# A change to a kernel

A Trainium2 kernel in raw Bass. Each change is traced through the code before it is run; then its result is given, and at the end why.

## The inputs

From the reference program:

~~~python
kernel_name = 'mk_conv_preact_d2_conv_nchw512_r2_f55387'
~~~

The reference program's inputs, by name, type and shape:

~~~text
x: float32 [16, 256, 32, 32]
L0_conv_conv_w: float32 [64, 256, 1, 1]
L0_conv_conv_b: float32 [64]
L0_conv_conv_k_w: float32 [1, 2, 1, 1]
L0_conv_conv_k_b: float32 [1]
L0_conv_conv_k2_w: float32 [1, 2, 1, 1]
L0_conv_conv_k2_b: float32 [1]
L0_conv_conv_kernel_w: float32 [25, 1, 1, 1]
L0_conv_conv_kernel_b: float32 [25]
L0_conv_conv_kernel2_w: float32 [9, 1, 1, 1]
L0_conv_conv_kernel2_b: float32 [9]
L0_conv_adap_bias: float32 [64]
L0_conv_atrous_bias: float32 [64]
L0_conv_fuse_w: float32 [256, 128, 1, 1]
L0_conv_fuse_b: float32 [256]
L1_conv_Wq: float32 [256, 256]
L1_conv_Wkv: float32 [512, 256]
L1_conv_Wout_w: float32 [256, 256]
L1_conv_Wout_b: float32 [256]
L1_conv_rel_h: float32 [31, 16]
L1_conv_rel_w: float32 [31, 16]
~~~

## The kernel

This version passes the check below.

~~~python
from contextlib import ExitStack
import numpy as np
import concourse.bass as bass
from concourse import mybir
F32 = mybir.dt.float32
BF16 = mybir.dt.bfloat16
ALU = mybir.AluOpType
ACT = mybir.ActivationFunctionType
AX = mybir.AxisListType
N, C, H, W = 16, 256, 32, 32
HW = H * W
HALF = HW // 2
NC2 = C // 128
CM = 64
GROUP = 8
EPS = 1e-5
BATCH = 4
BATCHES = N // BATCH
PAIRS = N // 2
PITCH = W + 2
PLANE = (H // 2 + 1) * PITCH
RING = 12
CG, NG = 8, 8
DX = 5
SLOTS = 2 * DX
KP = SLOTS * CG
PASSES = 3
KINDS = 4
TERMS = PASSES * KINDS
SPAN = (H // 2 + 2) * PITCH
RUN = SPAN - 2
GSET = 4 * SPAN
GRING, WRING = 3, 3
QUAD = 32
WSET = PASSES * 4 * QUAD
VALS = 2 * 4 * TERMS
WIN = 16
KEYS = WIN * WIN
IN0, IN1 = 8, 24
CHAINS = ((0, 1, 2, 3), (4, 5, 6, 7), (8, 9, 10, 11), (12, 13), (14,), (15,))
CHAIN_OF = {n: b for b, images in enumerate(CHAINS) for n in images}
EARLY = 3
LATE_AT = 3
BY_VECTOR = ((N - 2, 1), (N - 1, 1))
STATS = [4 * (n + 1) for n in range(N - 2)] + [4 * N - 6, 4 * N - 4]
CONST = 128 + 8 + 8
LOADC = 256 + 80 + 8
def build(nc, x, first, loads, fusion, tables, wkv, wout_t, out):
    with ExitStack() as ctx:
        def sb(name, shape, dt=F32):
            return ctx.enter_context(nc.sbuf_tensor(name, shape, dt))
        def pb(name, size):
            return ctx.enter_context(nc.psum_tensor(name, [128, size], F32))
        def sem(name):
            return ctx.enter_context(nc.semaphore(name))
        xs = sb("xs", [128, N * NC2 * HW])
        fc = sb("fc", [128, 2 + RING * PLANE + PITCH + 2])
        gs = sb("gs", [128, GRING * GSET])
        wd = sb("wd", [128, WRING * WSET])
        y = sb("y", [128, HW])
        cst = sb("cst", [128, CONST])
        used = [2 * GSET]
        def early(*shape):
            size = int(np.prod(shape))
            used[0] += size
            ap = gs[:, used[0] - size:used[0]]
            names = "abcde"[:len(shape)]
            return ap.rearrange(f"p ({' '.join(names)}) -> p {' '.join(names)}", **dict(zip(names, shape)))
        wv, wot, ldc, tm, gx = early(512), early(512), early(LOADC), early(5 * 2 * TERMS), early(NG * N)
        bst, sq = early(BATCH, NC2, 2, 6), early(BATCHES * 4)
        gmean, gneg, gvar, rstd, cenx = (early(BATCHES, BATCH, NC2) for _ in range(5))
        gm, gmr = early(NC2, N), early(BATCHES, NC2, BATCH)
        gmat, eye, sel, gmask = cst[:, 0:128], cst[0:KP, 128:136], ldc[0:CM, 256:336], ldc[0:CM, 336:344]
        cw = ldc[:, 0:256].rearrange("p (c m) -> p c m", c=NC2)
        cb, yb, fb, wb, own, other = (cst[:, a:b] for a, b in (
            (136, 137), (137, 138), (138, 140), (140, 142), (142, 143), (143, 144)))
        fw = sb("fw", [128, 2 * C])
        wk, bk, mix_a, mix_c, mix_d = (tm[0:KP, 2 * TERMS * i:2 * TERMS * (i + 1)] for i in range(5))
        awq = sb("awq", [128, 2 * TERMS])
        cwq = sb("cwq", [128, 2 * TERMS])
        dtq = sb("dtq", [128, 2 * TERMS])
        dall = sb("dall", [128, VALS])
        vals = sb("vals", [128, 2 * VALS])
        gr = sb("gr", [128, NG * N])
        gsum = sb("gsum", [128, NG])
        nwb1 = sb("nwb1", [128, NC2])
        nwb2 = sb("nwb2", [128, NC2])
        wbk = sb("wbk", [128, NC2])
        mv = sb("mv", [128, N, NC2, 2])
        fbias = sb("fbias", [128, N])
        acc = sb("acc", [128, N, NC2, 2])
        blk = sb("blk", [128, N * NC2, 3, 3])
        minus_half = sb("minus_half", [128, NC2 * BATCH])
        b6 = sb("b6", [128, 2, 2, 6])
        mvl = sb("mvl", [128, 2, 2])
        at = sb("at", [128, NC2 * C])
        chain = [sb(f"chain{b}", [128, 216]) for b in range(2)]
        def part(b, o, size):
            return chain[b % 2][:, o:o + size]
        cmean, cneg, cvar, crstd, cshift = ([part(b, 8 * i, 8) for b in range(2)] for i in range(5))
        wrow, wsum, cen, gnw, vec = ([part(b, o, n) for b in range(2)]
                                     for o, n in ((40, 48), (88, 32), (120, 32), (152, 32), (184, 32)))
        wlate = sb("wlate", [128, NC2 * BATCH * CM])
        wsc = [t.rearrange("p (c j m) -> p c j m", c=NC2, j=BATCH)
               for t in (y[:, 0:512], y[:, 512:1024], y[:, 0:512], wlate[:, :])]
        junkl = [wd[:, 512 * b:512 * (b + 1)].bitcast(BF16) for b in range(2)]
        junk = sb("junk", [128, HW], BF16)
        py = [pb(f"py{b}", HW) for b in range(2)]
        pf = pb("pf", NC2 * HW)
        s_const = sem("first_constants_loaded")
        s_fw = sem("fusion_weights_loaded")
        s_tm = sem("tap_tables_loaded")
        s_x = [sem(f"x_loaded{n}") for n in range(N + 1)]
        s_attw = sem("attention_weights_loaded")
        s_gs = [sem(f"shifted_copies_loaded{b}") for b in range(GRING)]
        s_dve = sem("dve_step")
        s_pool = sem("pool_step")
        s_half = sem("minus_half_ready")
        s_bias = sem("statistic_biases_ready")
        s_zero = sem("pads_zeroed")
        s_gin = sem("channel_stats_ready")
        s_xs = sem("x_sums_ready")
        s_gout = sem("group_stats_done")
        s_var = sem("variance_ready")
        s_rstd = sem("rstd_ready")
        s_gmr = sem("shift_ready")
        s_wsc = sem("scaled_weights_ready")
        s_pbias = sem("shift_product_done")
        s_fbias = sem("f_bias_ready")
        s_fmm = sem("f_products_done")
        s_fev = sem("f_stored")
        s_gm = sem("pixel_means_ready")
        s_ybias = sem("fusion_bias_product_done")
        s_fb = sem("fusion_bias_ready")
        s_gmm = sem("g_product_done")
        s_gx = sem("g_spread")
        s_rep = sem("g_copied_to_slots")
        s_gall = sem("g_and_d_ready")
        s_wd0 = sem("first_weights_ready")
        s_wd = sem("weights_ready")
        s_taps = sem("taps_done")
        s_ya = sem("first_half_stored")
        s_y = sem("y_ready")
        s_fuse = sem("fusion_done")
        s_res = sem("x1_part_ready")
        s_stat = sem("x1_statistic_done")
        s_statd = sem("x1_statistic_done_by_vector")
        s_blk = sem("block_sums_ready")
        s_atm = sem("attention_product_done")
        s_at = sem("attention_matrix_ready")
        s_grp = sem("x1_group_sums_done")
        s_cvar = sem("x1_variance_ready")
        s_gnw = sem("window_means_ready")
        s_att = sem("inner_vectors_done")
        s_vec = sem("inner_vectors_stored")
        s_inner = sem("inner_blocks_added")
        s_innerd = sem("inner_blocks_added_by_vector")
        s_store = sem("stored")
        def x1(n, c):
            return xs[:, (n * NC2 + c) * HW:(n * NC2 + c + 1) * HW]
        def image(ap):
            return ap.rearrange("p (r c) -> p r c", c=W)
        def channel_values(t):
            return t.rearrange("p (s j q o) -> p s j q o", s=2, j=PASSES, q=4)
        def table(t, s):
            return t[0:KP, TERMS * s:TERMS * (s + 1)].rearrange("p (j o) -> p j o", j=PASSES).unsqueeze(2).to_broadcast(
                [KP, PASSES, 4, KINDS])
        def per_group(ap):
            return ap.unsqueeze(1).unsqueeze(3).to_broadcast([KP, PASSES, 4, KINDS])
        def g_of(n, s):
            return per_group(gr[0:KP, 4 * N * s + n:4 * N * (s + 1):N])
        def diagonals(h, j0, j1):
            return wd[0:KP, h % WRING * WSET + 128 * j0:h % WRING * WSET + 128 * j1].rearrange("p (t m) -> p t m", m=CG)
        def spread(v, h, j0, j1):
            o = 4 * TERMS * (h % 2)
            return v[:, o + 16 * j0:o + 16 * j1].unsqueeze(2).to_broadcast([KP, 16 * (j1 - j0), CG])
        def eyes(j0, j1):
            return eye.unsqueeze(1).to_broadcast([KP, 16 * (j1 - j0), CG])
        def by_parity(ap):
            return ap.rearrange("p (a t w) -> p t a w", t=2, w=W)
        GSUMS, SHIFT, GPIX, GREP, YBIAS = 0, HALF, 3 * HALF, 3 * HALF + 32, 3 * HALF + 160
        def small(b):
            if b >= EARLY:
                return py[(b - EARLY) % 2][:, 0:HALF]
            return py[CHAINS[b][-1] % 2][:, 0:HALF]
        def products(b):
            if b >= EARLY:
                return py[(b - EARLY) % 2][:, HALF:HW]
            return py[(CHAINS[b][-1] + 1) % 2][:, 0:HALF]
        def quad(r):
            return slice(QUAD * r, QUAD * (r + 1))
        LO, HI = slice(0, 64), slice(64, 128)
        x_v = x.rearrange("n (c p) h w -> p (n c) (h w)", p=128)
        out_v = out.rearrange("n (c p) h w -> p (n c) (h w)", p=128)
        def add_inner(engine, n):
            b = CHAIN_OF[n]
            size = len(CHAINS[b])
            v = vec[b % 2][:, 0:8 * size].rearrange("p (c j w) -> p c j w", c=NC2, j=size)
            j = n - CHAINS[b][0]
            for c in range(NC2):
                img = image(x1(n, c))
                for k in range(2):
                    rows = img[:, IN0 + 8 * k:IN0 + 8 * k + 8, IN0:IN1].rearrange("p r (b c) -> p r b c", b=2)
                    vecs = v[:, c, j, 2 * k:2 * k + 2].unsqueeze(1).unsqueeze(3)
                    ins = engine.tensor_tensor(rows, rows, vecs.to_broadcast([128, 8, 2, 8]), ALU.add)
            return ins
        block = ctx.enter_context(nc.Block())
        @block.sync
        def _(sp):
            for n in range(N - 1):
                sp.dma_start(xs[:, n * NC2 * HW:(n + 1) * NC2 * HW].rearrange("p (c f) -> p c f", c=NC2),
                             x_v[:, n * NC2:(n + 1) * NC2, :]).then_inc(s_x[n], 16)
            for c in range(NC2):
                sp.dma_start(x1(N - 1, c), x_v[:, (N - 1) * NC2 + c, :]).then_inc(s_x[N - 1 + c], 16)
            sp.dma_start(wv.rearrange("p (k c) -> p k c", k=2),
                         wkv[C:2 * C, :].rearrange("(k p) c -> p k c", p=128)).then_inc(s_attw, 16)
            sp.dma_start(wot.rearrange("p (k o) -> p k o", k=2),
                         wout_t.rearrange("(k p) o -> p k o", p=128)).then_inc(s_attw, 16)
            sp.wait_ge(s_zero, 3)
            def copies(h):
                n, part_ = h // 2, h % 2
                sp.wait_ge(s_fev, n + 1)
                if h == 2:
                    sp.wait_ge(s_atm, 1)
                    sp.wait_ge(s_wsc, BATCHES)
                if h >= GRING:
                    sp.wait_ge(s_taps, h - GRING + 1)
                for q in range(4):
                    rows = fc[4 * part_ + q:128:NG, n % RING * PLANE:n % RING * PLANE + RUN]
                    step = rows.ap[0][0]
                    src = bass.AP(rows.tensor, rows.offset, [[step, 2 * CG], [1, DX], [1, RUN]])
                    o = h % GRING * GSET + q * SPAN
                    sp.dma_start(gs[0:KP, o:o + RUN], src).then_inc(s_gs[h % GRING], 16)
            def store_rows(n, r0, r1):
                src = xs[:, n * NC2 * HW:(n + 1) * NC2 * HW].rearrange("p (c f) -> p c f", c=NC2)
                sp.dma_start(out_v[:, n * NC2:(n + 1) * NC2, r0 * W:r1 * W],
                             src[:, :, r0 * W:r1 * W]).then_inc(s_store, 16)
            def outer(n):
                sp.wait_ge(s_res, 4 * n + 4)
                store_rows(n, 0, IN0)
                store_rows(n, IN1, H)
            def inner(n):
                if n < N - 2:
                    sp.wait_ge(s_inner, n + 1)
                else:
                    sp.wait_ge(s_innerd, n - (N - 3))
                store_rows(n, IN0, IN1)
            copies(0)
            copies(1)
            sp.dma_start(fw[:, :], fusion).then_inc(s_fw, 16)
            for n in range(1, N):
                copies(2 * n)
                copies(2 * n + 1)
                if n >= 3:
                    outer(n - 3)
                for b, images in enumerate(CHAINS):
                    if n - images[-1] in (5, 6):
                        for m in images[2 * (n - images[-1] - 5):][:2]:
                            inner(m)
            for n in range(N - 3, N):
                outer(n)
            for m in range(CHAINS[2][0], N):
                inner(m)
            sp.wait_ge(s_store, 16 * 3 * N)
        @block.gpsimd
        def _(pool):
            steps = [0]
            def link(ins):
                steps[0] += 1
                ins.then_inc(s_pool, 1)
                pool.wait_ge(s_pool, steps[0])
            pool.memset(minus_half[:, :], -0.5).then_inc(s_half, 1)
            pool.memset(fc[:, 0:2 + RING * PLANE].rearrange("p (r c) -> p r c", c=2)[:, 0::PITCH // 2, :],
                        0.0).then_inc(s_zero, 1)
            pool.memset(fc[:, 2:2 + RING * PLANE].rearrange("p (i f) -> p i f", i=RING)[:, :, 0:W], 0.0).then_inc(s_zero, 1)
            pool.memset(fc[:, 2 + RING * PLANE:], 0.0).then_inc(s_zero, 1)
            pool.wait_ge(s_half, 1)
            pool.wait_ge(s_const, 32)
            for k in range(BATCHES):
                pool.wait_ge(s_var, k + 1)
                pool.tensor_tensor(rstd[:, k].rearrange("p j c -> p (j c)"), gvar[:, k].rearrange("p j c -> p (j c)"),
                                   minus_half[:, :], ALU.pow).then_inc(s_rstd, 1)
                pool.wait_ge(s_rstd, k + 1)
                pool.tensor_tensor(gmr[:, k].rearrange("p c j -> p j c"), gmean[:, k], rstd[:, k],
                                   ALU.mult).then_inc(s_gmr, 1)
                if k == 2:
                    pool.wait_ge(s_fmm, BATCH)
                pool.tensor_tensor(wsc[k], cw[:, :, 0:CM].unsqueeze(2).to_broadcast([128, NC2, BATCH, CM]),
                                   rstd[:, k].rearrange("p j c -> p c j").unsqueeze(3).to_broadcast(
                                       [128, NC2, BATCH, CM]), ALU.mult).then_inc(s_wsc, 1)
            pool.wait_ge(s_gall, 1)
            def weights(n):
                if n == 2:
                    pool.wait_ge(s_wd0, 3)
                v = vals[0:KP, VALS * (n % 2):VALS * (n % 2 + 1)]
                for s in range(2):
                    ins = pool.tensor_tensor(channel_values(v)[:, s], table(awq, s), g_of(n, s), ALU.mult)
                link(ins)
                link(pool.tensor_tensor(v, v, dall[0:KP, :], ALU.add))
                link(pool.tensor_scalar(v, v, 0.0, None, ALU.max))
                for h in (2 * n, 2 * n + 1):
                    if h >= WRING:
                        pool.wait_ge(s_taps, h - WRING + 1)
                    pool.tensor_tensor(diagonals(h, 0, PASSES), spread(v, h, 0, PASSES), eyes(0, PASSES),
                                       ALU.mult).then_inc(s_wd, 1)
            def window_means(b):
                images = CHAINS[b]
                size = len(images)
                jc = NC2 * size
                blocks = blk[:, NC2 * images[0]:NC2 * (images[-1] + 1)]
                rows = wrow[b % 2][:, 0:6 * jc].rearrange("p (m a b) -> p m a b", a=2, b=3)
                sums = wsum[b % 2][:, 0:4 * jc].rearrange("p (m a b) -> p m a b", a=2, b=2)
                shift = cshift[b % 2][:, 0:jc]
                cens = cen[b % 2][:, 0:4 * jc]
                pool.wait_ge(s_cvar, b + 1)
                pool.tensor_tensor(crstd[b % 2][:, 0:jc], cvar[b % 2][:, 0:jc], minus_half[:, 0:jc], ALU.pow)
                pool.tensor_tensor(shift.rearrange("p (j c) -> p j c", c=NC2),
                                   cmean[b % 2][:, 0:jc].rearrange("p (j c) -> p j c", c=NC2),
                                   wbk[:, :].unsqueeze(1).to_broadcast([128, size, NC2]), ALU.add)
                pool.wait_ge(s_blk, images[-1] + 1)
                link(pool.tensor_tensor(rows, blocks[:, :, 0:2, :], blocks[:, :, 1:3, :], ALU.add))
                link(pool.tensor_tensor(sums, rows[:, :, :, 0:2], rows[:, :, :, 1:3], ALU.add))
                link(pool.tensor_tensor(cens.rearrange("p (m w) -> p m w", w=4),
                                        wsum[b % 2][:, 0:4 * jc].rearrange("p (m w) -> p m w", w=4),
                                        shift.unsqueeze(2).to_broadcast([128, jc, 4]), ALU.subtract))
                pool.tensor_tensor(gnw[b % 2][:, 0:4 * jc].rearrange("p (c j w) -> p j c w", c=NC2, j=size),
                                   cens.rearrange("p (j c w) -> p j c w", c=NC2, j=size),
                                   crstd[b % 2][:, 0:jc].rearrange("p (j c) -> p j c", c=NC2).unsqueeze(3).to_broadcast(
                                       [128, size, NC2, 4]), ALU.mult).then_inc(s_gnw, 1)
            def inner(n):
                pool.wait_ge(s_vec, CHAIN_OF[n] + 1)
                add_inner(pool, n).then_inc(s_inner, 1)
            weights(1)
            for p in range(1, N):
                if p + 1 < N:
                    weights(p + 1)
                for b, images in enumerate(CHAINS[:EARLY]):
                    if images[-1] + 3 == p:
                        window_means(b)
                    if p - images[-1] in (4, 5):
                        for n in images[2 * (p - images[-1] - 4):][:2]:
                            inner(n)
            inner(CHAINS[EARLY][0] - 2)
            window_means(EARLY)
            inner(CHAINS[EARLY][0] - 1)
            for n in CHAINS[EARLY]:
                inner(n)
            window_means(EARLY + 1)
            window_means(EARLY + 2)
        @block.scalar
        def _(act):
            act.dma_start(cst[:, :], first).then_inc(s_const, 16)
            act.dma_start(ldc, loads).then_inc(s_const, 16)
            act.dma_start(tm[0:KP], tables).then_inc(s_tm, 16)
            sums = [0]
            def x_sum(n, c):
                act.wait_ge(s_x[n + c] if n == N - 1 else s_x[n], 16)
                for e, (func, scale) in enumerate(((ACT.Copy, 1.0 / HW), (ACT.Square, HW ** -0.5))):
                    m = sums[0]
                    sums[0] += 1
                    if m >= 2:
                        act.wait_ge(s_xs, m - 1)
                    act.activation(junkl[m % 2], x1(n, c), func, scale=scale,
                                   accum_out=mv[:, n, c, e:e + 1]).then_inc(s_xs, 1)
            def f_bias(k):
                act.wait_ge(s_pbias, k + 1)
                act.activation(fbias[:, BATCH * k:BATCH * (k + 1)], pf[:, SHIFT + BATCH * k:SHIFT + BATCH * (k + 1)],
                               ACT.Identity, scale=-1.0, bias=cb).then_inc(s_fbias, 1)
            def store_f(k, j):
                n = BATCH * k + j
                src = (pf[:, 0:HW] if k == BATCHES - 1 else py[j // 2][:, :])[:, j % 2 * HALF:(j % 2 + 1) * HALF]
                act.wait_ge(s_fmm, n + 1)
                act.wait_ge(s_fbias, k + 1)
                o = 2 + n % RING * PLANE + PITCH
                dst = fc[:, o:o + PLANE - PITCH].rearrange("p (r c) -> p r c", c=PITCH)[:, :, 0:W]
                act.activation(dst, image(src), ACT.Relu, bias=fbias[:, n:n + 1]).then_inc(s_fev, 1)
            act.wait_ge(s_const, 32)
            act.wait_ge(s_zero, 3)
            for k in range(BATCHES):
                x_sum(BATCH * k + 1, 0)
                x_sum(BATCH * k + 1, 1)
                if k == BATCHES - 1:
                    x_sum(N - 1, 0)
                if k:
                    f_bias(k - 1)
                    for j in range(BATCH):
                        store_f(k - 1, j)
                if k < BATCHES - 1:
                    x_sum(BATCH * k + 3, 0)
            act.wait_ge(s_atm, 1)
            act.activation(at[:, :], pf[:, HW:HW + NC2 * C], ACT.Copy).then_inc(s_at, 1)
            f_bias(BATCHES - 1)
            def store_first(n):
                act.wait_ge(s_taps, 2 * n + 1)
                if n:
                    act.wait_ge(s_fuse, 4 * n)
                for t, mine in enumerate((own, other)):
                    act.activation(y[:, t * HALF:(t + 1) * HALF], py[n % 2][:, 0:HALF], ACT.Copy,
                                   scale=mine).then_inc(s_ya, 1)
            def late_f(first_):
                for h in range(2 * first_, 2 * first_ + 4):
                    act.wait_ge(s_gs[h % GRING], 64 * (h // GRING + 1))
                for j in range(first_, first_ + 2):
                    store_f(BATCHES - 1, j)
            stats = [0]
            def statistics(n, c):
                act.wait_ge(s_res, 4 * n + 2 * c + 2)
                for e, (func, scale, bias) in enumerate(((ACT.Identity, KEYS / HW, nwb1),
                                                         (ACT.Square, KEYS * HW ** -0.5, nwb2))):
                    m = stats[0]
                    stats[0] += 1
                    if m:
                        act.wait_ge(s_stat, m)
                    act.activation(junk[:, :], x1(n, c), func, scale=scale, bias=bias[:, c:c + 1],
                                   accum_out=acc[:, n, c, e:e + 1]).then_inc(s_stat, 1)
            act.wait_ge(s_bias, 1)
            for n in range(N):
                if n == LATE_AT + 1:
                    late_f(2)
                store_first(n)
                if n == 0:
                    late_f(0)
                if n >= 1:
                    for c in range(NC2):
                        if (n - 1, c) not in BY_VECTOR:
                            statistics(n - 1, c)
            statistics(N - 1, 0)
        @block.vector
        def _(dve):
            steps = [0]
            def link(ins):
                steps[0] += 1
                ins.then_inc(s_dve, 1)
                dve.wait_ge(s_dve, steps[0])
            def x_stats(n, cs):
                for c in cs:
                    dve.wait_ge(s_x[n + c] if n == N - 1 else s_x[n], 16)
                    for h in range(2):
                        ins = dve.bn_stats(bst[:, n % BATCH, c, h, :], x1(n, c)[:, h * HALF:(h + 1) * HALF])
                link(ins)
                for c in cs:
                    ins = dve.bn_aggr(mv[:, n, c, :], bst[:, n % BATCH, c, :, :].rearrange("p h s -> p (h s)"))
                link(ins)
            def squares(k):
                m = mv[:, BATCH * k:BATCH * k + 3:2, :, :]
                s = sq[:, 4 * k:4 * k + 4].rearrange("p (j c) -> p j c", c=NC2)
                link(dve.tensor_tensor(s, m[:, :, :, 0], m[:, :, :, 0], ALU.mult))
                dve.tensor_tensor(m[:, :, :, 1], m[:, :, :, 1], s, ALU.add)
            def last_square(k):
                m = mv[:, BATCH * k + 3, 1, :]
                dve.scalar_tensor_tensor(out=m[:, 1:2], in0=m[:, 0:1], scalar=m[:, 0:1], in1=m[:, 1:2],
                                         op0=ALU.mult, op1=ALU.add).then_inc(s_gin, 1)
            def variance(k):
                dve.wait_ge(s_gout, k + 1)
                out2 = pf[:, GSUMS + 16 * k:GSUMS + 16 * (k + 1)].rearrange("p (j c s) -> p j c s", j=BATCH, c=NC2)
                link(dve.tensor_copy(gmean[:, k], out2[:, :, :, 0]))
                link(dve.scalar_tensor_tensor(out=gneg[:, k], in0=gmean[:, k], scalar=-1.0, in1=gmean[:, k],
                                              op0=ALU.mult, op1=ALU.mult))
                dve.scalar_tensor_tensor(out=gvar[:, k], in0=out2[:, :, :, 1], scalar=EPS, in1=gneg[:, k],
                                         op0=ALU.add, op1=ALU.add).then_inc(s_var, 1)
                link(dve.tensor_tensor(cenx[:, k], mv[:, BATCH * k:BATCH * (k + 1), :, 0], gmean[:, k], ALU.subtract))
            def pixel_means(k):
                dve.wait_ge(s_rstd, k + 1)
                dve.tensor_tensor(gm[:, :, BATCH * k:BATCH * (k + 1)].rearrange("p c j -> p j c"), cenx[:, k],
                                  rstd[:, k], ALU.mult).then_inc(s_gm, 1)
            def constants():
                dve.wait_ge(s_tm, 16)
                dve.wait_ge(s_const, 32)
                dve.tensor_scalar(nwb1[:, :], wb, -1.0 * KEYS / HW, None, ALU.mult)
                dve.tensor_scalar(nwb2[:, :], wb, -1.0 * KEYS * HW ** -0.5, None, ALU.mult)
                dve.tensor_scalar(wbk[:, :], wb, float(KEYS), None, ALU.mult).then_inc(s_bias, 1)
                dt = dtq[0:KP, :]
                dve.tensor_tensor(awq[0:KP, :], wk, mix_a, ALU.mult)
                dve.scalar_tensor_tensor(out=cwq[0:KP, :], in0=wk, scalar=1.0 / N, in1=mix_c, op0=ALU.mult, op1=ALU.mult)
                link(dve.tensor_tensor(dt, mix_a, mix_c, ALU.add))
                link(dve.tensor_tensor(dt, dt, bk, ALU.mult))
                dve.tensor_tensor(dt, dt, mix_d, ALU.add)
                link(dve.tensor_tensor(fb, fb, wb, ALU.add))
            for k in range(BATCHES):
                x_stats(BATCH * k, (0, 1))
                if k:
                    variance(k - 1)
                x_stats(BATCH * k + 2, (0, 1))
                if k:
                    pixel_means(k - 1)
                squares(k)
                x_stats(BATCH * k + 3, (1,))
                last_square(k)
                if k == 0:
                    constants()
            variance(BATCHES - 1)
            pixel_means(BATCHES - 1)
            dve.wait_ge(s_gmm, 1)
            dve.scalar_tensor_tensor(out=gx[0:CM].rearrange("p (g n) -> p g n", g=NG),
                                     in0=pf[0:CM, GPIX:GPIX + N].unsqueeze(1).to_broadcast([CM, NG, N]),
                                     scalar=cb[0:CM, :], in1=gmask.unsqueeze(2).to_broadcast([CM, NG, N]),
                                     op0=ALU.add, op1=ALU.mult).then_inc(s_gx, 1)
            dve.wait_ge(s_rep, 1)
            link(dve.tensor_scalar(gr[0:KP, :], pf[0:KP, GREP:GREP + NG * N], 0.0, None, ALU.max))
            v0 = vals[0:KP, 0:VALS]
            da = dall[0:KP, :]
            vs, ds = channel_values(v0), channel_values(da)
            dve.tensor_tensor(vs[:, 0], table(awq, 0), g_of(0, 0), ALU.mult)
            link(dve.reduce_sum(gsum[0:KP, :], gr[0:KP, :].rearrange("p (g n) -> p g n", g=NG), AX.X))
            dve.tensor_tensor(vs[:, 1], table(awq, 1), g_of(0, 1), ALU.mult)
            for s in range(2):
                ins = dve.tensor_tensor(ds[:, s], table(cwq, s), per_group(gsum[0:KP, 4 * s:4 * s + 4]), ALU.mult)
            link(ins)
            for s in range(2):
                ins = dve.tensor_tensor(ds[:, s], ds[:, s], table(dtq, s), ALU.add)
            ins.then_inc(s_gall, 1)
            dve.wait_ge(s_gall, 1)
            link(dve.tensor_tensor(v0, v0, da, ALU.add))
            for h, j0, j1 in ((0, 0, 1), (0, 1, PASSES), (1, 0, PASSES)):
                dve.scalar_tensor_tensor(out=diagonals(h, j0, j1), in0=spread(v0, h, j0, j1), scalar=0.0,
                                         in1=eyes(j0, j1), op0=ALU.max, op1=ALU.mult).then_inc(s_wd0, 1)
            def residual(n):
                for c in range(NC2):
                    rows = by_parity(x1(n, c))
                    for t in range(2):
                        bank = 2 * c + t
                        dve.wait_ge(s_fuse, 4 * n + bank + 1)
                        dve.scalar_tensor_tensor(out=rows[:, t], in0=image(pf[:, bank * HALF:(bank + 1) * HALF]),
                                                 scalar=fb[:, c:c + 1], in1=rows[:, t], op0=ALU.add,
                                                 op1=ALU.add).then_inc(s_res, 1)
            def merge(n):
                dve.wait_ge(s_taps, 2 * n + 2)
                for t, mine in enumerate((other, own)):
                    half = y[:, t * HALF:(t + 1) * HALF]
                    dve.wait_ge(s_ya, 2 * n + t + 1)
                    dve.scalar_tensor_tensor(out=half, in0=py[n % 2][:, HALF:HW], scalar=mine, in1=half,
                                             op0=ALU.mult, op1=ALU.add).then_inc(s_y, 1)
            def block_sums(n, cs=(0, 1)):
                dve.wait_ge(s_res, 4 * n + 4)
                for c in cs:
                    v = image(x1(n, c))[:, 4:28, 4:28]
                    for a in range(3):
                        ins = dve.reduce_sum(blk[:, n * NC2 + c, a, :],
                                             v[:, 8 * a:8 * a + 8, :].rearrange("p r (b c) -> p b r c", b=3), AX.XY)
                if 1 in cs:
                    ins.then_inc(s_blk, 1)
            def statistics(n, c):
                k = BY_VECTOR.index((n, c))
                dve.wait_ge(s_res, 4 * n + 2 * c + 2)
                for h in range(2):
                    ins = dve.bn_stats(b6[:, k, h, :], x1(n, c)[:, h * HALF:(h + 1) * HALF])
                link(ins)
                link(dve.bn_aggr(mvl[:, k, :], b6[:, k, :, :].rearrange("p h s -> p (h s)")))
                a = acc[:, n, c, :]
                link(dve.tensor_scalar(a[:, 0:1], mvl[:, k, 0:1], float(KEYS), wbk[:, c:c + 1], ALU.mult, ALU.subtract))
                link(dve.tensor_scalar(mvl[:, k, 1:2], mvl[:, k, 1:2], float(KEYS * KEYS), None, ALU.mult))
                dve.scalar_tensor_tensor(out=a[:, 1:2], in0=a[:, 0:1], scalar=a[:, 0:1], in1=mvl[:, k, 1:2],
                                         op0=ALU.mult, op1=ALU.add).then_inc(s_statd, 1)
            def group_variance(b):
                jc = NC2 * len(CHAINS[b])
                sums = small(b)
                dve.wait_ge(s_grp, b + 1)
                if b >= 2:
                    dve.wait_ge(s_inner, CHAINS[b - 2][-1] + 1)
                link(dve.tensor_copy(cmean[b % 2][:, 0:jc], sums[:, 0:2 * jc:2]))
                link(dve.scalar_tensor_tensor(out=cneg[b % 2][:, 0:jc], in0=cmean[b % 2][:, 0:jc], scalar=-1.0,
                                              in1=cmean[b % 2][:, 0:jc], op0=ALU.mult, op1=ALU.mult))
                dve.scalar_tensor_tensor(out=cvar[b % 2][:, 0:jc], in0=sums[:, 1:2 * jc:2], scalar=EPS * KEYS * KEYS,
                                         in1=cneg[b % 2][:, 0:jc], op0=ALU.add, op1=ALU.add).then_inc(s_cvar, 1)
            def inner_vectors(b):
                size = 8 * len(CHAINS[b])
                dve.wait_ge(s_att, b + 1)
                dve.tensor_copy(vec[b % 2][:, 0:size], products(b)[:, 0:size]).then_inc(s_vec, 1)
            merge(0)
            dve.wait_ge(s_ybias, 1)
            dve.tensor_tensor(fb, pf[:, YBIAS:YBIAS + NC2], fb, ALU.add).then_inc(s_fb, 1)
            dve.wait_ge(s_fb, 1)
            for n in range(N):
                for b, images in enumerate(CHAINS[:EARLY]):
                    if images[-1] + 2 == n:
                        group_variance(b)
                    if images[-1] + 3 == n:
                        inner_vectors(b)
                if n == N - 1:
                    group_variance(EARLY)
                    statistics(N - 2, 1)
                residual(n)
                if n < N - 1:
                    merge(n + 1)
                    block_sums(n)
            inner_vectors(EARLY)
            statistics(N - 1, 1)
            group_variance(EARLY + 1)
            block_sums(N - 1, (0,))
            inner_vectors(EARLY + 1)
            block_sums(N - 1, (1,))
            group_variance(EARLY + 2)
            dve.wait_ge(s_vec, EARLY + 2)
            add_inner(dve, N - 2).then_inc(s_innerd, 1)
            inner_vectors(EARLY + 2)
            dve.wait_ge(s_vec, EARLY + 3)
            add_inner(dve, N - 1).then_inc(s_innerd, 1)
        @block.tensor
        def _(pe):
            pe.wait_ge(s_const, 32)
            def groups(k):
                pe.wait_ge(s_gin, k + 1)
                pe.wait_ge(s_xs, 6 * (k + 1))
                pe.matmul(pf[:, GSUMS + 16 * k:GSUMS + 16 * (k + 1)], gmat, mv[:, BATCH * k:BATCH * (k + 1)].rearrange("p j c s -> p (j c s)"),
                          start=True, stop=True).then_inc(s_gout, 1)
            def shifts(k):
                pe.wait_ge(s_gmr, k + 1)
                if k:
                    pe.wait_ge(s_fbias, k)
                for c in range(NC2):
                    mm = pe.matmul(pf[:, SHIFT + BATCH * k:SHIFT + BATCH * (k + 1)], cw[:, c, :], gmr[:, k, c, :],
                                   start=(c == 0), stop=(c == NC2 - 1))
                mm.then_inc(s_pbias, 1)
            def f_image(k, j, dst):
                pe.wait_ge(s_wsc, k + 1)
                for c in range(NC2):
                    for t, parts in enumerate((LO, HI)):
                        mm = pe.matmul(dst[parts, :], wsc[k][:, c, j, :], by_parity(x1(BATCH * k + j, c))[:, t],
                                       start=(c == 0), stop=(c == NC2 - 1))
                mm.then_inc(s_fmm, 1)
            def f_early(k, j):
                if k:
                    pe.wait_ge(s_fev, BATCH * (k - 1) + j + 1)
                f_image(k, j, py[j // 2][:, j % 2 * HALF:(j % 2 + 1) * HALF])
            def f_late(j):
                f_image(BATCHES - 1, j, pf[:, j % 2 * HALF:(j % 2 + 1) * HALF])
            def attention_matrix(c):
                for e in range(NC2):
                    mm = pe.matmul(pf[:, HW + C * c:HW + C * (c + 1)], wv[:, C * e + 128 * c:C * e + 128 * (c + 1)],
                                   wot[:, C * e:C * (e + 1)], start=(e == 0), stop=(e == NC2 - 1))
                return mm
            groups(0)
            shifts(0)
            for j in range(BATCH):
                f_early(0, j)
            groups(1)
            shifts(1)
            for j in range(BATCH):
                f_early(1, j)
            groups(2)
            shifts(2)
            f_early(2, 0)
            f_early(2, 1)
            groups(3)
            f_early(2, 2)
            f_early(2, 3)
            pe.wait_ge(s_gm, BATCHES)
            for c in range(NC2):
                mm = pe.matmul(pf[0:CM, GPIX:GPIX + N], cw[:, c, 0:CM], gm[:, c, :], start=(c == 0), stop=(c == NC2 - 1))
            mm.then_inc(s_gmm, 1)
            shifts(3)
            pe.wait_ge(s_gx, 1)
            pe.matmul(pf[0:KP, GREP:GREP + NG * N], sel, gx[0:CM], start=True, stop=True).then_inc(s_rep, 1)
            pe.wait_ge(s_attw, 32)
            attention_matrix(0)
            attention_matrix(1).then_inc(s_atm, 1)
            def round_(n, s, j):
                h = 2 * n + s
                for q in range(4):
                    w0 = h % WRING * WSET + (4 * j + q) * QUAD
                    g0 = h % GRING * GSET + q * SPAN + j * PITCH
                    rows = gs[0:KP, g0:g0 + (H // 2) * PITCH].rearrange("p (r c) -> p r c", c=PITCH)[:, :, 0:W]
                    mm = pe.matmul(py[n % 2][quad(q), s * HALF:(s + 1) * HALF], wd[0:KP, w0:w0 + QUAD], rows,
                                   start=(j == 0), stop=(j == PASSES - 1))
                return mm
            def taps(n, s):
                h = 2 * n + s
                pe.wait_ge(s_gs[h % GRING], 64 * (h // GRING + 1))
                if n:
                    pe.wait_ge(s_wd, h - 1)
                for j in range(PASSES):
                    if n == 0 and s == 0 and j < 2:
                        pe.wait_ge(s_wd0, j + 1)
                    if n == 0 and s == 1 and j == 0:
                        pe.wait_ge(s_wd0, 3)
                    mm = round_(n, s, j)
                mm.then_inc(s_taps, 1)
            def fuse(n):
                pe.wait_ge(s_y, 2 * n + 2)
                if n == 0:
                    pe.wait_ge(s_at, 1)
                    pe.wait_ge(s_fb, 1)
                    pe.wait_ge(s_fev, N - 2)
                if n == LATE_AT:
                    pe.wait_ge(s_fev, N)
                for c in range(NC2):
                    for t in range(2):
                        bank = 2 * c + t
                        if n:
                            pe.wait_ge(s_res, 4 * (n - 1) + bank + 1)
                        pe.matmul(pf[:, bank * HALF:(bank + 1) * HALF],
                                  fw[:, t * C + 128 * c:t * C + 128 * (c + 1)],
                                  y[:, t * HALF:(t + 1) * HALF], start=True, stop=True).then_inc(s_fuse, 1)
            def group_product(b):
                first_, size = CHAINS[b][0], len(CHAINS[b])
                pe.wait_ge(s_stat, STATS[CHAINS[b][-1]])
                pe.matmul(small(b)[:, 0:4 * size], gmat, acc[:, first_:first_ + size].rearrange("p j c s -> p (j c s)"),
                          start=True, stop=True).then_inc(s_grp, 1)
            def attention(b):
                size = 4 * len(CHAINS[b])
                pe.wait_ge(s_gnw, b + 1)
                for o in range(NC2):
                    for c in range(NC2):
                        mm = pe.matmul(products(b)[:, size * o:size * (o + 1)],
                                       at[:, C * c + 128 * o:C * c + 128 * (o + 1)],
                                       gnw[b % 2][:, size * c:size * (c + 1)], start=(c == 0), stop=(c == NC2 - 1))
                mm.then_inc(s_att, 1)
            for n in range(N):
                if n == 0:
                    pe.wait_ge(s_fev, 9)
                elif n == 1:
                    pe.wait_ge(s_fev, 11)
                else:
                    pe.wait_ge(s_ya, 2 * (n - 1))
                for b, images in enumerate(CHAINS[:EARLY]):
                    if images[-1] + 4 == n:
                        pe.wait_ge(s_cvar, b + 1)
                    if images[-1] + 5 == n:
                        pe.wait_ge(s_vec, b + 1)
                taps(n, 0)
                if n == 0:
                    pe.wait_ge(s_fw, 16)
                    for c in range(NC2):
                        mm = pe.matmul(pf[:, YBIAS + c:YBIAS + c + 1], fw[:, 128 * c:128 * (c + 1)], yb,
                                       start=True, stop=True)
                    mm.then_inc(s_ybias, 1)
                    f_late(0)
                    pe.wait_ge(s_fbias, BATCHES)
                    f_late(1)
                    pe.wait_ge(s_fev, 10)
                else:
                    for b, images in enumerate(CHAINS[:EARLY]):
                        if images[-1] + 3 == n:
                            pe.wait_ge(s_ya, 2 * n)
                            group_product(b)
                        if images[-1] + 4 == n:
                            pe.wait_ge(s_ya, 2 * n)
                            attention(b)
                    fuse(n - 1)
                if n == 1:
                    pe.wait_ge(s_fev, 12)
                elif n >= 2:
                    pe.wait_ge(s_y, 2 * (n - 1))
                taps(n, 1)
                if n == LATE_AT:
                    pe.wait_ge(s_res, 4 * (n - 1) + 2)
                    f_late(2)
                    f_late(3)
            pe.wait_ge(s_vec, EARLY)
            group_product(EARLY)
            fuse(N - 1)
            attention(EARLY)
            pe.wait_ge(s_statd, 1)
            group_product(EARLY + 1)
            attention(EARLY + 1)
            pe.wait_ge(s_statd, 2)
            group_product(EARLY + 2)
            attention(EARLY + 2)
def kernel(**inputs):
    import concourse.bacc as bacc
    from concourse.bass_utils import run_bass_kernel_spmd as run
    a = {k: np.ascontiguousarray(v) for k, v in inputs.items()}
    taps1, taps2 = a["L0_conv_conv_kernel_w"].reshape(-1), a["L0_conv_conv_kernel2_w"].reshape(-1)
    bias1, bias2 = a["L0_conv_conv_kernel_b"], a["L0_conv_conv_kernel2_b"]
    mix1 = np.concatenate([a["L0_conv_conv_k_w"].reshape(-1), a["L0_conv_conv_k_b"]])
    mix2 = np.concatenate([a["L0_conv_conv_k2_w"].reshape(-1), a["L0_conv_conv_k2_b"]])
    tables = np.zeros((2, CG, DX, 5, 2, PASSES, 2, 2), np.float32)
    for rho in range(2):
        for dx in range(-2, 3):
            for s in range(2):
                for j in range(PASSES):
                    for b in range(2):
                        dy = rho - 2 + 2 * j - (b ^ s)
                        for kind, (w, bias, mix) in enumerate(((taps1, bias1, mix1), (taps2, bias2, mix2))):
                            if abs(dy) > 2 or kind and (dy % 2 or dx % 2):
                                continue
                            t = (dy + 2) // 2 * 3 + (dx + 2) // 2 if kind else (dy + 2) * 5 + dx + 2
                            for i, v in enumerate((w[t], bias[t], *mix)):
                                tables[rho, :, dx + 2, i, s, j, b, kind] = v
    channel = np.arange(128)
    group_mean = (channel[:, None] // GROUP == channel[None, :] // GROUP).astype(np.float32) / GROUP
    slot_c = np.arange(KP) // DX % CG
    fmap = np.arange(CM)
    sel = np.zeros((128, KP), np.float32)
    sel[:CM] = fmap[:, None] // NG == slot_c[None, :]
    gmask = np.zeros((128, NG), np.float32)
    gmask[:CM] = fmap[:, None] % NG == np.arange(NG)[None, :]
    eye = np.zeros((128, CG), np.float32)
    eye[:KP] = slot_c[:, None] == np.arange(CG)[None, :]
    q, b, kind, c = np.unravel_index(channel, (4, 2, 2, CG))
    order = [CM * kind + NG * c + 4 * (b ^ t) + q for t in range(2)]
    masks = np.stack([b == 0, b == 1], 1).astype(np.float32)
    cw_t = a["L0_conv_conv_w"].reshape(CM, C).T.reshape(NC2, 128, CM).transpose(1, 0, 2)
    cw_2 = np.concatenate([cw_t, cw_t], 2).reshape(128, 256)
    fw_t = a["L0_conv_fuse_w"].reshape(C, 2 * CM).T
    conv_b = a["L0_conv_conv_b"].reshape(CM, 1)
    y_bias = np.concatenate([a["L0_conv_adap_bias"], a["L0_conv_atrous_bias"]])[order[0]].reshape(2 * CM, 1)
    fuse_b = a["L0_conv_fuse_b"].reshape(NC2, 128).T
    wout_b = a["L1_conv_Wout_b"].reshape(NC2, 128).T
    arrays = {
        "x": a["x"],
        "first": np.concatenate([group_mean, eye, np.concatenate([conv_b, conv_b], 0), y_bias, fuse_b,
                                 wout_b, masks], 1),
        "loads": np.concatenate([cw_2, sel, gmask], 1),
        "fusion": np.concatenate([fw_t[order[0]], fw_t[order[1]]], 1),
        "tables": tables.reshape(KP, 5 * 2 * TERMS),
        "wkv": a["L1_conv_Wkv"],
        "wout_t": a["L1_conv_Wout_w"].T,
    }
    arrays = {k + "_dram": np.ascontiguousarray(v) for k, v in arrays.items()}
    nc = bacc.Bacc("TRN2", target_bir_lowering=False, num_devices=1)
    args = [nc.dram_tensor(k, v.shape, mybir.dt.from_np(v.dtype), kind="ExternalInput").ap()
            for k, v in arrays.items()]
    out = nc.dram_tensor("out_dram", (N, C, H, W), F32, kind="ExternalOutput").ap()
    build(nc, *args, out)
    return run(nc, [arrays], core_ids=[0]).results[0]["out_dram"]
~~~

## The check

Each version is built for the chip and then run in the instruction-level simulator with its race detector on. The run must end, and the outputs must be finite and agree with the reference within bounds. A version can fail by a data race, a semaphore race, a deadlock, NaN or inf, wrong values, a read of memory that it has not written, or a refusal by the build. The simulator fills memory that was never written with NaN and refuses most reads of bytes that still belong to an earlier tile.

## Change 1, to the kernel above

~~~diff
--- before.py
+++ after.py
@@ -376,17 +376,30 @@
                 act.activation(dst, image(src), ACT.Relu, bias=fbias[:, n:n + 1]).then_inc(s_fev, 1)
             act.wait_ge(s_const, 32)
             act.wait_ge(s_zero, 3)
-            for k in range(BATCHES):
-                x_sum(BATCH * k + 1, 0)
-                x_sum(BATCH * k + 1, 1)
-                if k == BATCHES - 1:
-                    x_sum(N - 1, 0)
-                if k:
-                    f_bias(k - 1)
-                    for j in range(BATCH):
-                        store_f(k - 1, j)
-                if k < BATCHES - 1:
-                    x_sum(BATCH * k + 3, 0)
+            def x_sums(n):
+                x_sum(n, 0)
+                x_sum(n, 1)
+            x_sums(1)
+            x_sum(3, 0)
+            x_sums(5)
+            x_sum(7, 0)
+            f_bias(0)
+            store_f(0, 0)
+            store_f(0, 1)
+            x_sums(9)
+            x_sum(11, 0)
+            store_f(0, 2)
+            store_f(0, 3)
+            f_bias(1)
+            store_f(1, 0)
+            store_f(1, 1)
+            x_sums(13)
+            store_f(1, 2)
+            x_sum(15, 0)
+            store_f(1, 3)
+            f_bias(2)
+            for j in range(BATCH):
+                store_f(2, j)
             act.wait_ge(s_atm, 1)
             act.activation(at[:, :], pf[:, HW:HW + NC2 * C], ACT.Copy).then_inc(s_at, 1)
             f_bias(BATCHES - 1)
@@ -631,13 +644,17 @@
                 return mm
             groups(0)
             shifts(0)
-            for j in range(BATCH):
-                f_early(0, j)
+            f_early(0, 0)
+            f_early(0, 1)
             groups(1)
+            f_early(0, 2)
+            f_early(0, 3)
             shifts(1)
-            for j in range(BATCH):
-                f_early(1, j)
+            f_early(1, 0)
+            f_early(1, 1)
             groups(2)
+            f_early(1, 2)
+            f_early(1, 3)
             shifts(2)
             f_early(2, 0)
             f_early(2, 1)
~~~

### Trace

1. The diff, hunk by hunk.
- Hunk 1 (scalar queue): the `for k in range(BATCHES)` loop is unrolled and reordered. It touches `x_sum` (semaphores `s_x`, `s_xs`; buffers `mv`, `junkl` inside `wd`), `f_bias` (`s_pbias`, `s_fbias`, `pf` bank 1, `fbias`) and `store_f` (`s_fmm`, `s_fev`, `py` banks, `fc`).
- Hunk 2 (tensor queue): `groups(1)` moves between `f_early(0, 1)` and `f_early(0, 2)`; `groups(2)` moves between `f_early(1, 1)` and `f_early(1, 2)`; `shifts(1)` and `shifts(2)` follow images 3 and 7. It touches `pf` banks 0 and 1, `py` banks, `s_gin`, `s_xs`, `s_gout`, `s_gmr`, `s_fmm`.

2. The set of sums. Old order: (1,0)(1,1)(3,0), (5,0)(5,1)(7,0), (9,0)(9,1)(11,0), (13,0)(13,1)(15,0). New order: `x_sums(1)`, `x_sum(3, 0)`, `x_sums(5)`, `x_sum(7, 0)`, `x_sums(9)`, `x_sum(11, 0)`, `x_sums(13)`, `x_sum(15, 0)`. Both the set and the sequence are the same. In the old loop k=3 took `x_sum(N - 1, 0)`, which is now `x_sum(15, 0)`. Each gives two increments, so `s_xs` is 6, 12, 18, 24 after the batches, matching `pe.wait_ge(s_xs, 6 * (k + 1))`. For n=15 the wait is still on `s_x[15]`, channel 0's own load.

3. Could the junk buffers race where other activations stand between sums? For m=6, the wait is `s_xs >= 5`, so activation 4, the last user of `junkl[0]`, is complete. Only the scalar queue increments `s_xs`, and the counter `sums[0]` still runs with the calls. At the far end `wd` is overwritten by `diagonals`, on the vector queue and, behind `s_gall`, on the gpsimd queue. These follow `s_gmm`, which follows `groups(3)` and its `s_xs >= 24`. Closed for the last sum, m=23.

4. The sets of stores. New order: images 0, 1, 2, 3, 4, 5, 6, 7, then 8 to 11 from `store_f(2, j)`. Each `s_fev` value therefore still names the same image, and `s_fmm` on the tensor queue also still rises in image order 0 to 11. `f_bias(0)` precedes store 0, `f_bias(1)` precedes store 4, `f_bias(2)` precedes store 8. Each store also waits `s_fbias >= k + 1` before it reads `fbias`, so same-engine completion is covered.

5. Can `groups(1)` overwrite or collide with bank 0 of `pf` while the vector engine reads `out2` of batch 0? The Trainium skill's PSUM page says two engines in one bank and quadrant collide even at disjoint columns, so the column offset 16k is no defence. The queue before `groups(1)` holds `shifts(0)` with `pe.wait_ge(s_gmr, 1)`. That increment comes from a gpsimd multiply behind `s_rstd`, itself behind `s_var >= 1`. `s_var` is put on the last read of `out2`, and the earlier read is linked. So the reads are complete. `groups(2)` now follows `shifts(1)`, with `s_gmr >= 2`, so `variance(1)` has read. `groups(3)` follows `shifts(2)` as before. Closed by the `s_gmr` waits.

6. Bank 1 of `pf`: `shifts(k)` writes, `f_bias(k-1)` reads. `if k: pe.wait_ge(s_fbias, k)` stays inside `shifts`. `shifts(1)` waits for one bias and `shifts(2)` for two. The reading side waits `s_pbias`. No other early matmul writes bank 1. Closed.

7. `py` banks: image j of a batch uses bank j. `f_early(1, 0)` waits `s_fev >= 1`, `f_early(1, 2)` waits 3, `f_early(2, 3)` waits 8. Each is exactly the read of that bank by the preceding batch. The interleaved `groups` matmul falls between whole accumulation groups and into another bank, so its `start=True` clears no bits of an open group. The LO and HI outputs lie in different quadrants.

8. Does every early read have its data? `f_early(1, j)` reads images 4 to 7 after `groups(1)`; `s_gin >= 2` and `s_xs >= 12` there imply that the vector and scalar queues have passed the loads of all four. `f_early(0, 2)` comes after `groups(0)`, so images 2 and 3 are covered too. `f_early(2, j)` comes after `groups(2)`. The scaled weights are guarded by `s_wsc >= k + 1`.

9. Weight buffer reuse: `wsc[0]` and `wsc[2]` are both `y[:, 0:512]`. The gpsimd queue at k=2 waits `s_fmm >= 4`, meaning images 0 to 3 are done. Since the image order is unchanged, 4 still means that. `wsc[1]` and `wsc[3]` have no clash with it.

10. Is there a cycle? Scalar first runs sums through `s_xs` 12, needing only loads and itself. Vector gives `s_gin` 1 without outside help except loads. Tensor runs `groups(0)`; vector gives `s_var` 1; gpsimd gives `s_gmr` 1 and `s_wsc` 1. Tensor runs `shifts(0)` and images 0 and 1, so scalar passes `f_bias(0)` and stores 0 and 1 (`s_fev` 2).
Tensor then needs for `groups(1)` `s_gin` 2 and `s_xs` 12. The vector queue reaches `last_square(1)` after `variance(0)` and `pixel_means(0)`, both satisfied. Images 2 and 3 follow, `s_fmm` 4.

11. Middle trip. Scalar makes `s_xs` 18, then stores 2 and 3. `variance(1)` needs `s_gout` 2, given; gpsimd gives `s_gmr` 2 and `s_wsc` 2. `shifts(1)` has `s_fbias` 1. `f_bias(1)` passes. Images 4 and 5 need `s_fev` 1 and 2, given. `groups(2)` needs `s_gin` 3, which stands behind `variance(1)` only, and `s_xs` 18, given. Images 6 and 7 need `s_fev` 3 and 4. These stores came before `f_bias(1)` and need only `s_fmm` 4, given.

12. Last trip. Scalar takes sums of 13, store 6 on `s_fmm` 7, the sum of 15 (`s_xs` 24), store 7 on `s_fmm` 8. `variance(2)` has `s_gout` 3; gpsimd k=2 has `s_fmm` 4 and gives `s_gmr` 3, `s_wsc` 3. `shifts(2)` needs `s_fbias` 2, given. Images 8 and 9 need `s_fev` 5 and 6; `groups(3)` needs `s_xs` 24, issued before anything that depends on it; images 10 and 11 need `s_fev` 7 and 8. `f_bias(2)` has `s_pbias` 3. `variance(3)` gets `s_gout` 4, and the unchanged tail goes on. No wait looks forward.

13. `fc` and `gs`: stores 0 to 11 go to distinct ring places, and copies wait `s_fev >= n + 1` as before. The early tables in the third `gs` set are still protected at h=2 by `s_atm` and `s_wsc` 4. The tensor engine's reads of `gmr` and `ldc` all precede `attention_matrix(1)`. Closed.

14. Weighing. No arithmetic, operand or shape changes, and no space is added. The riskiest new access is the write of `groups(1)` and `groups(2)` into `pf` bank 0 at an earlier point; `pe.wait_ge(s_gmr, k + 1)` in the preceding `shifts` closes it. The forward walk finds no cycle. The forecast is that the version passes.

Verdict before the run: it passes the check (chance of passing: 96 in 100).

### Result

The version passed the check. It also gave the right result on a Trainium2 chip.

## Why change 1 passed

A near version deadlocked:

~~~text
DeadlockException: Deadlock detected!
simulate(): machine quiescent with 41 timeline(s) still parked — deadlock:
  core 0 I-1117: parked on SemWait { wait: SyncWait { sync_type: semaphore, id: 131, ant_name: Some("group_stats_done"), wait_mode: sem_ge_imm, wait_value: Some(2), wait_reg: None }, receive_overhead_ns: 7 }
  core 0 I-1650: parked on SemWait { wait: SyncWait { sync_type: semaphore, id: 130, ant_name: Some("x_sums_ready"), wait_mode: sem_ge_imm, wait_value: Some(12), wait_reg: None }, receive_overhead_ns: 29 }
[cut]
~~~

From that version to this one:

~~~diff
--- before.py
+++ after.py
@@ -377,15 +377,28 @@
             act.wait_ge(s_const, 32)
             act.wait_ge(s_zero, 3)
-            for k in range(BATCHES):
-                x_sum(BATCH * k + 1, 0)
-                x_sum(BATCH * k + 1, 1)
-                if k == BATCHES - 1:
-                    x_sum(N - 1, 0)
-                if k:
-                    f_bias(k - 1)
-                    for j in range(BATCH):
-                        store_f(k - 1, j)
-                if k < BATCHES - 1:
-                    x_sum(BATCH * k + 3, 0)
+            def x_sums(n):
+                x_sum(n, 0)
+                x_sum(n, 1)
+            x_sums(1)
+            x_sum(3, 0)
+            x_sums(5)
+            x_sum(7, 0)
+            f_bias(0)
+            store_f(0, 0)
+            store_f(0, 1)
+            x_sums(9)
+            x_sum(11, 0)
+            store_f(0, 2)
+            store_f(0, 3)
+            f_bias(1)
+            store_f(1, 0)
+            store_f(1, 1)
+            x_sums(13)
+            store_f(1, 2)
+            x_sum(15, 0)
+            store_f(1, 3)
+            f_bias(2)
+            for j in range(BATCH):
+                store_f(2, j)
             act.wait_ge(s_atm, 1)
             act.activation(at[:, :], pf[:, HW:HW + NC2 * C], ACT.Copy).then_inc(s_at, 1)
@@ -634,6 +647,6 @@
             f_early(0, 0)
             f_early(0, 1)
+            groups(1)
             f_early(0, 2)
-            groups(1)
             f_early(0, 3)
             shifts(1)
~~~

The easiest break was a cycle between scalar and tensor queues. `groups(k)` waits `pe.wait_ge(s_xs, 6 * (k + 1))`, while a store holds back every later sum until its product exists (`act.wait_ge(s_fmm, n + 1)`). The rule, from the code: no sum needed by `groups(k)` may stand behind a store whose product stands behind `groups(k)`.

In the near version the scalar loop at k=1 issues `x_sum` for image 5 twice, then `f_bias(0)` and four stores, and only then `x_sum(BATCH * k + 3, 0)` for image 7. `s_xs` stops at 6 + 4 = 10. The fourth store needs `s_fmm` 4, from `f_early(0, 3)`, which stands after `groups(1)`. The message shows a wait on `x_sums_ready` for 12, likely `groups(1)`, and one on `group_stats_done` for 2, which is `variance(1)`. The store parked on `s_fmm` is inferred.

Here `x_sum(7, 0)` stands before `f_bias(0)`, so 12 is reached before any store. `groups(2)` needs 18; ahead of `x_sum(11, 0)` stand only stores 0 and 1, whose products precede `groups(1)`. `groups(3)` needs 24; ahead of `x_sum(15, 0)` the latest store is image 6, whose `f_early(1, 2)` precedes `groups(3)`. The kernel before the change was protected by issuing all four `f_early(0, j)` before `groups(1)`.

The trace in hindsight. The forecast was right. Steps 10 to 12 decided it by walking the queues together with `s_xs` 12, 18 and 24.

Step 11 is false in two places. "stands behind `variance(1)` only": `pixel_means(1)` also stands before `last_square(2)` and waits `s_rstd` 2. "need only `s_fmm` 4": `store_f` also waits `s_fbias` 1. Step 10 is also false where it says the first sums need "only loads and itself": the scalar queue first passes `act.wait_ge(s_zero, 3)`, which the gpsimd memsets raise. All three waits are met, so the walk stands.

The last step ranked the `pf` bank 0 write as riskiest. Its closing by `s_gmr` is sound, but the near run shows the sharper risk in the order of sums and stores. The result settles that this order ends and gives right values, in the simulator and on the chip.

To carry over. When a product that waits on a count is moved ahead of other products on the tensor queue, check that every increment making up that count is issued on its own queue before any wait on a product now behind it.
